# A change to a kernel

A Trainium2 kernel in raw Bass. Each change is traced through the code before it is run; then its result is given, and at the end why.

## The inputs

From the reference program:

~~~python
kernel_name = 'mk_macaron_d1_jaxref_r8_41ccc1'
~~~

The reference program's inputs, by name, type and shape:

~~~text
L0_attn_x: float32 [1, 2048, 128]
L0_attn_W_kv: float32 [128, 32]
L0_attn_g_kv: float32 [32]
L0_attn_W_kdec: float32 [32, 128]
L0_attn_W_vdec: float32 [32, 128]
L0_attn_W_q: float32 [128, 64]
L0_attn_W_qdec: float32 [64, 128]
L0_attn_W_krope: float32 [128, 512]
L0_attn_W_qrope: float32 [64, 512]
L0_attn_W_o: float32 [128, 128]
L0_ffn_Wqkv: float32 [6, 128, 3072]
L0_ffn_q_scale: float32 [6, 64]
L0_ffn_k_scale: float32 [6, 64]
L0_ffn_Wo: float32 [6, 1024, 128]
L0_ffn_ln_g: float32 [6, 128]
L0_ffn_ln_b: float32 [6, 128]
L0_ffn_W1: float32 [6, 128, 682]
L0_ffn_b1: float32 [6, 682]
L0_ffn_W2: float32 [6, 341, 128]
L0_ffn_b2: float32 [6, 128]
~~~

## The kernel

This version passes the check below. Parts that the changes do not touch are left out, as marked.

~~~python
from contextlib import ExitStack
import numpy as np
import concourse.bass as bass
from concourse import mybir
class NormBuffers:
    def __init__(self, M, V, src, xc, sq, ve, rs, dg):
        self.M, self.V, self.src, self.xc, self.sq, self.ve, self.rs, self.dg = M, V, src, xc, sq, ve, rs, dg
ALU = mybir.AluOpType
ACT = mybir.ActivationFunctionType
F32 = mybir.dt.float32
BF16 = mybir.dt.bfloat16
X = mybir.AxisListType.X
P = 128
T = 2048
TILES = T // P
DEPTH = 6
HEADS = 16
DH = 64
WIN = 32
HU = 4
UT = HEADS // HU
UNITS = TILES * UT
KEYS = P + WIN
STRIP = 64
SKEYS = STRIP + WIN
INNER = 341
CH = [(0, 128), (128, 128), (256, 85)]
G = 4
GT = T // G
NEG = -1.0e30
# ... lines 31 to 36 stand in the diff
VR = 8
WA, WF = 16 * 8, 16 * 12
SEMAPHORES = (
    "const_in consts_ready x_in wa_in wf_in"
    " xs_ready tab_ready qk_ready squared summed clamped inv_ready t1_ready t2_ready rotated k_normed"
    " tr_ready tr_read s_ready k_carried maxed negated exped recip_ready weighted pt_ready pt_read v_ready v_read"
    " v_strips_0 v_strips_1 v_strips_2 v_strips_3"
    " o_ready ot_read y_ready x_b_ready"
# ... lines 45 to 54 stand in the diff
    f = np.float32
    half = np.arange(0, DH, 2, dtype=f)
    inv = (f(1.0) / (f(10000.0) ** (half / f(DH)))).astype(f)
    t = np.arange(T, dtype=f)
    fr = (t[:, None] * inv[None, :]).astype(f)
    fr = np.concatenate([fr, fr], -1)
    base = ((half + f(0.4 * DH)) / f(1.4 * DH)).astype(f)
    base = np.concatenate([base, base])
    local = (np.arange(T) % P - P // 2) / (WIN // 2)
# ... lines 64 to 68 left out
    ws = np.stack([gain * sin * sgn * grow, sin * sgn / grow], 1)
    wc = wc.reshape(TILES, P, 2, DH).transpose(1, 0, 2, 3)
    ws = ws.reshape(TILES, P, 2, DH).transpose(1, 0, 2, 3)
# ... lines 72 to 74 left out
    at, js = np.arange(P)[:, None] % STRIP, np.arange(SKEYS)[None, :]
    band = np.where((js >= at) & (js <= at + WIN), 0.0, NEG)
    first = np.where((i < STRIP) & (js < WIN), NEG, band)
    wmask = np.stack([first, band], 1)
    causal = np.where(j <= i, 0.0, NEG)
    inv2 = (1.0 / 10000.0 ** (np.arange(0, RD, 2, dtype=f) / RD)).astype(f)
    fr2 = np.outer(t, inv2).astype(f)
    e2 = np.concatenate([fr2, fr2], -1)
    ac, as_ = np.zeros((P, T)), np.zeros((P, T))
# ... lines 84 to 90 stand in the diff
def macaron_kernel(nc, i, c, out):
    with ExitStack() as ctx:
        def sb(name, shape, dt=F32):
            return ctx.enter_context(nc.sbuf_tensor(name, shape, dt))
        z = {n: ctx.enter_context(nc.semaphore(n)) for n in SEMAPHORES.split()}
        x_res = sb("x_res", [P, T])
        x_a = sb("x_a", [P, 1 + T + P])
        x_b = sb("x_b", [P, 1 + T])
        ident = sb("ident", [P, P])
        ident_h = sb("ident_h", [P, P], BF16)
        wmask = sb("wmask", [P, 2, SKEYS], BF16)
        causal = sb("causal", [P, P], BF16)
# ... lines 103 to 106 left out
        zeros = sb("zeros", [P, P])
        x_dram = i["L0_attn_x"].rearrange("a (n p) d -> p (a n) d", p=P)
        out_dram = out.rearrange("a (n p) d -> p (a n) d", p=P)
        load_input(nc, z, c, x_dram, x_res, x_a, x_b, ident, ident_h, wmask, causal, carry_f, mean_w, ones_w, neg_half, zeros)
        outer_norm(nc, z, "na", 0, x_res, x_a, ident, mean_w, ones_w, neg_half)
        window_stack(nc, z, i, c, 0, G, x_a, x_b, ident, ident_h, wmask, carry_f, mean_w, ones_w, neg_half, zeros)
# ... lines 113 to 120 left out
def load_input(nc, z, c, x_dram, x_res, x_a, x_b, ident, ident_h, wmask, causal, carry_f, mean_w, ones_w, neg_half, zeros):
    with ExitStack() as st:
        x_tok = st.enter_context(nc.sbuf_tensor("x_tok", [P, TILES, P], F32))
        wmask_f = st.enter_context(nc.sbuf_tensor("wmask_f", [P, 2, SKEYS], F32))
        causal_f = st.enter_context(nc.sbuf_tensor("causal_f", [P, P], F32))
        tp = st.enter_context(nc.psum_tensor("turned_in", [P, 2, GT], F32))
# ... lines 127 to 144 left out
        def _(pe):
            pe.wait_ge(z["const_in"], 64)
            for n in range(G):
# ... lines 148 to 150 left out
                for m in range(4):
                    mm = pe.transpose(tp[:, n % 2, m * P:(m + 1) * P], x_tok[:, 4 * n + m, :], ident[:, :])
# ... lines 153 to 166 left out
def norm_var(nc, z, pe, b, mean_w, q, n):
# ... lines 168 to 170 left out
    for m in range(GT // P):
        mm = pe.matmul(b.V[:, m:m + 1], b.sq(n)[:, m * P:(m + 1) * P], mean_w[:, 0:1], start=True, stop=True)
# ... lines 173 to 203 left out
def outer_norm(nc, z, tag, q0, x_res, x_a, ident, mean_w, ones_w, neg_half):
    with ExitStack() as st:
# ... lines 206 to 208 left out
        ps = st.enter_context(nc.psum_tensor(f"{tag}_ps", [P, 2, GT], F32))
# ... lines 210 to 242 left out
def window_stack(nc, z, i, c, k, q0, x_a, x_b, ident, ident_h, wmask, carry_f, mean_w, ones_w, neg_half, zeros):
    with ExitStack() as st:
        def sb(name, shape, dt=F32):
            return st.enter_context(nc.sbuf_tensor(f"{name}_{k}", shape, dt))
# ... lines 247 to 269 left out
        sums = sb("sums", [P, 2, HU])
# ... lines 271 to 281 left out
        ps = st.enter_context(nc.psum_tensor(f"ps_{k}", [P, 8, 512], F32))
# ... lines 283 to 288 left out
        scores = ps[:, 2:4, 0:2 * SKEYS].rearrange("p b (r j) -> p b r j", r=2)
# ... lines 290 to 313 left out
        def _(sp):
# ... lines 315 to 320 left out
            def attention_scales(L):
                for q, name in enumerate(("L0_ffn_q_scale", "L0_ffn_k_scale")):
                    row = i[name][bass.ds(L, 1)]
# ... lines 324 to 392 left out
                        nc.gpsimd.tensor_tensor(rot[:, n % 4], t1[:, n % 2], t2[:, n % 2], ALU.add).then_inc(z["rotated"], 1)
# ... lines 394 to 405 left out
        def _(pe):
            pe.wait_ge(z["consts_ready"], 8 + 4 * (k + 1))
            with pe.Fori(0, DEPTH) as L:
# ... lines 409 to 493 left out
                def up(n, m):
                    j = 3 * n + m
                    lo, w = CH[m]
# ... lines 497 to 527 left out
        def _(act):
            with act.Fori(0, DEPTH) as L:
                def slot(s, pair, part):
# ... lines 531 to 552 left out
                    if live(LAG_S):
# ... lines 554 to 557 left out
                        for h in range(HU):
                            e = nc.scalar.activation(prob[:, n % 2, h, :], scores[:, h % 2, h // 2, :], ACT.Exp, scale=inv[:, n % 4, h:h + 1],
                                                     bias=nmx[:, n % 2, h:h + 1], accum_out=sums[:, n % 2, h:h + 1])
# ... lines 561 to 576 left out
                def gelu(n, m):
# ... lines 578 to 582 left out
                    nc.scalar.activation(f2["gl"][0:w, j % 2, :], ps[0:w, 4 + j % 2, :], ACT.Gelu,
                                         bias=vec[0:w, 6 + m:7 + m]).then_inc(z["gelu_ready"], 1)
# ... lines 585 to 597 left out
        def _(dve):
            with dve.Fori(0, DEPTH) as L:
                def slot(s, pair, part):
# ... lines 601 to 626 left out
                    if live(LAG_Y) and (s - LAG_Y) % UT == UT - 1:
                        dve.wait_ge(z["y_ready"], tiles_out(L, s, pair))
                        tile = pair * 2 + (s - LAG_Y - (UT - 1)) // UT
                        cols = bass.ds(tile * P + 1, P)
# ... lines 631 to 646 left out
                        nc.vector.tensor_reduce(ss[:, s % 2], sq[:, s % 2].rearrange("p (h d) -> p h d", d=DH), X, ALU.add).then_inc(z["summed"], 1)
# ... lines 648 to 685 left out
                    nc.vector.tensor_copy(f2["src"][64:P, n % 2, :], x_b[64:P, n * GT:(n + 1) * GT]).then_inc(z["sh_hi"], 1)
# ... lines 687 to 693 left out
                for n in range(G):
# ... lines 695 to 707 left out
                    cols = slice(1 + n * GT, 1 + (n + 1) * GT)
                    nc.vector.scalar_tensor_tensor(x_a[:, cols], ps[:, 6 + n % 2, :], vec[:, 2:3], x_b[:, cols],
                                                   ALU.add, ALU.add).then_inc(z["x_a_ready"], 1)
def copy_on_pool(nc, dst, src, zeros):
    return nc.gpsimd.tensor_tensor(dst, src, zeros, ALU.add)
def mix(nc, z, k, x_res, x_a):
    with nc.Block() as block:
        @block.vector
        def _(dve):
            nc.vector.scalar_tensor_tensor(x_res[:, :], x_a[:, 1:1 + T], 0.5, x_res[:, :], ALU.mult, ALU.add).then_inc(z["mixed"], 1)
def store_output(nc, z, out_dram, x_res, ident):
    with ExitStack() as st:
        o_tok = st.enter_context(nc.sbuf_tensor("o_tok", [P, TILES, P], F32))
        tp = st.enter_context(nc.psum_tensor("turned_out", [P, 2, GT], F32))
        block = st.enter_context(nc.Block())
        @block.tensor
        def _(pe):
            for n in range(G):
                if n >= 2:
                    pe.wait_ge(z["out_ready"], n - 1)
                for m in range(4):
                    t = 4 * n + m
                    mm = pe.transpose(tp[:, n % 2, m * P:(m + 1) * P], x_res[:, t * P:(t + 1) * P], ident[:, :])
                mm.then_inc(z["out_t_ready"], 1)
# ... lines 732 to 741 left out
            sp.wait_ge(z["stored"], 16 * G)
def latent_attention(nc, z, i, c, x_res, x_a, x_b, ident, ident_h, causal, ones_w, neg_half, zeros):
    VW = CD + 1
    with ExitStack() as st:
        def sb(name, shape, dt=F32):
            return st.enter_context(nc.sbuf_tensor(name, shape, dt))
        wl_kv = sb("wl_kv", [P, KR])
        wl_q = sb("wl_q", [P, QR])
# ... lines 750 to 807 stand in the diff
            sp.dma_start(wl_q[:, :], i["L0_attn_W_q"]).then_inc(z["wl_in"], 16)
            with nc.allow_non_contiguous_dma(reason="a vector onto partitions"):
                sp.dma_start(g_kv[:, :], i["L0_attn_g_kv"].rearrange("(p a) -> p a", a=1)).then_inc(z["wl_in"], 16)
            sp.dma_start(wl_v[:, :], i["L0_attn_W_vdec"]).then_inc(z["wl_in"], 16)
            sp.dma_start(wl_o[:, :], i["L0_attn_W_o"]).then_inc(z["wl_in"], 16)
            sp.dma_start(ac[:, :], c["ac"]).then_inc(z["wl_in"], 16)
            sp.dma_start(as_[:, :], c["as_"]).then_inc(z["wl_in"], 16)
            sp.wait_ge(z["wl_zero"], len(wa))
            hf = RD // 2
            for n, name in (("q", "L0_attn_W_qrope"), ("k", "L0_attn_W_krope")):
                src = i[name].rearrange("p (h d) -> p h d", h=HEADS)
                sp.dma_start(wa[n][:, 0:HEADS, 0:RD], src).then_inc(z["wl_in"], 16)
                sp.dma_start(wa[n + "r"][:, 0:HEADS, 0:hf], src[:, :, hf:RD]).then_inc(z["wl_in"], 16)
# ... lines 821 to 831 stand in the diff
            for n in range(G):
                pool.wait_ge(z["lat_mse"], n + 1)
# ... lines 834 to 869 stand in the diff
                    pe.wait_ge(z["lat_kv"], n)
                    pe.wait_ge(z["lat_q"], n)
                pe.matmul(ps[0:KR, 0, :], wl_kv[:, :], x_a[:, cols], start=True, stop=True)
                pe.matmul(ps[0:QR, 1, :], wl_q[:, :], x_a[:, cols], start=True, stop=True).then_inc(z["lat_ready"], 1)
                pe.wait_ge(z["lat_sq"], n + 1)
                if n >= 1:
                    pe.wait_ge(z["lat_mse"], n)
                    pe.wait_ge(z["lat_kv"], n)
                for m in range(GT // P):
                    mm = pe.matmul(ps[:, 2, m:m + 1], lsq[:, m * P:(m + 1) * P], mean_kv[:, 0:1], start=True, stop=True)
                mm.then_inc(z["lat_ms"], 1)
                pe.wait_ge(z["lat_diag"], n + 1)
                pe.matmul(ps[0:KR, 2, :], ones_w[:, 0:KR], ldg, start=True, stop=True).then_inc(z["lat_rs"], 1)
            for n in range(G):
                pe.wait_ge(z["lat_kv"], n + 1)
                if n >= 2:
# ... lines 886 to 905 stand in the diff
                        pe.matmul(ps[:, 7, :], flat(ws["k"]), x_a[:, cols], start=True, stop=False)
# ... lines 907 to 978 stand in the diff
                    mm = pe.transpose(ps[:, n % 2, m * P:(m + 1) * P], oall[:, 4 * n + m, :], ident[:, :])
                mm.then_inc(z["lo_tr"], 1)
                pe.wait_ge(z["lo_copied"], n + 1)
                if n >= 2:
                    pe.wait_ge(z["lo_added"], n - 1)
                pe.matmul(ps[:, 2 + n % 2, :], wl_o[:, :], lot[:, n % 2, :], start=True, stop=True).then_inc(z["lo_mm"], 1)
        @block.scalar
        def _(act):
            for n in range(G):
                act.wait_ge(z["lat_ready"], n + 1)
                if n >= 1:
# ... lines 990 to 1019 stand in the diff
                cols = slice(n * GT, (n + 1) * GT)
                dve.wait_ge(z["lat_ms"], n + 1)
                if n >= 1:
                    dve.wait_ge(z["lat_pow"], n)
                nc.vector.tensor_scalar(lms[:, :], ps[:, 2, 0:GT // P], RMS_EPS, None, ALU.add).then_inc(z["lat_mse"], 1)
                dve.wait_ge(z["lat_pow"], n + 1)
                if n >= 1:
                    dve.wait_ge(z["lat_rs"], n)
                nc.vector.tensor_tensor(ldg, ident[:, :].unsqueeze(1).to_broadcast([P, GT // P, P]),
                                        lrs[:, :].unsqueeze(2).to_broadcast([P, GT // P, P]), ALU.mult).then_inc(z["lat_diag"], 1)
                dve.wait_ge(z["lat_rs"], n + 1)
# ... lines 1031 to 1118 stand in the diff
                nc.vector.tensor_copy(lot[:, n % 2, :], ps[:, n % 2, :]).then_inc(z["lo_copied"], 1)
                dve.wait_ge(z["lo_mm"], n + 1)
                nc.vector.tensor_tensor(x_res[:, cols], ps[:, 2 + n % 2, :], x_res[:, cols], ALU.add).then_inc(z["lo_added"], 1)
_INS = ["L0_attn_x", "L0_attn_W_kv", "L0_attn_g_kv", "L0_attn_W_kdec", "L0_attn_W_vdec", "L0_attn_W_q", "L0_attn_W_qdec",
        "L0_attn_W_krope", "L0_attn_W_qrope", "L0_attn_W_o", "L0_ffn_Wqkv", "L0_ffn_q_scale", "L0_ffn_k_scale", "L0_ffn_Wo",
        "L0_ffn_ln_g", "L0_ffn_ln_b", "L0_ffn_W1", "L0_ffn_b1", "L0_ffn_W2", "L0_ffn_b2"]
def kernel(**inputs):
    import concourse.bacc as _bacc
    from concourse.bass_utils import run_bass_kernel_spmd as _run
    nc = _bacc.Bacc("TRN2", target_bir_lowering=False, num_devices=1)
    arrays, ins, consts = {}, {}, {}
    for name in _INS:
        a = np.ascontiguousarray(inputs[name])
        arrays[f"in_{name}"] = a
        ins[name] = nc.dram_tensor(f"in_{name}", a.shape, mybir.dt.from_np(a.dtype), kind="ExternalInput").ap()
    for name, a in tables().items():
        arrays[f"const_{name}"] = a
        consts[name] = nc.dram_tensor(f"const_{name}", a.shape, F32, kind="ExternalInput").ap()
    out = nc.dram_tensor("out_0", (1, T, P), F32, kind="ExternalOutput").ap()
# ... lines 1138 to 1140 left out
~~~

## The check

Each version is built for the chip and then run in the instruction-level simulator with its race detector on. The run must end, and the outputs must be finite and agree with the reference within bounds. A version can fail by a data race, a semaphore race, a deadlock, NaN or inf, wrong values, a read of memory that it has not written, or a refusal by the build. The simulator fills memory that was never written with NaN and refuses most reads of bytes that still belong to an earlier tile.

## Change 1, to the kernel above

~~~diff
--- before.py
+++ after.py
@@ -31,6 +31,7 @@
 LN_EPS = 1e-5
 QR, KR, CD, RD = 64, 32, 8, 32
 QD = CD + RD
+QS = QD + 1
 RMS_EPS = 1e-6
 PAIRS = HEADS // 2
 LAG_R, LAG_V, LAG_T, LAG_S, LAG_P, LAG_O, LAG_Y = 1, 1, 2, 3, 4, 5, 7
@@ -45,10 +46,9 @@
     " sh_lo sh_hi mean_ready ln_centred ln_squared var_ready vare_ready pow_ready ln_diag rstd_ready ln_scaled ln_ready"
     " up_ready gelu_ready prod_ready down_ready x_a_ready"
     " xt_ready x_res_ready mixed out_t_ready out_ready stored"
-    " wl_in wl_zero wl_slots lat_ready lat_sq lat_q lat_ms lat_mse lat_pow lat_diag lat_rs lat_spread lat_kv v_mm v_copied"
-    " a_ready b_ready ra_ready rb_ready rope_ready"
-    " q_roped sel_ready sc_ready row_max row_top row_neg row_exp ptl_ready ptl_even ptl_odd pv_part ol_copied ol_summed"
-    " ol_rec ol_normed"
+    " wl_in wl_zero ws_ready vp_ready lat_ready lat_sq lat_q lat_ms lat_mse lat_pow lat_diag lat_rs lat_spread lat_kv v_mm v_copied"
+    " a_ready b_ready ra_ready rb_ready roped sel_ready s_ready_l s_read row_top m_ready m_read"
+    " t_ready exped_l pv_part osb_ready ol_summed ol_rec ol_normed"
     " lo_tr lo_copied lo_mm lo_added"
 )
 def tables():
@@ -84,7 +84,7 @@
     sg2 = np.concatenate([-np.ones(RD // 2), np.ones(RD // 2)])
     for h in range(2):
         ac[64 * h:64 * h + RD] = np.cos(e2).T
-        ac[64 * h + RD:64 * h + QD] = 1.0
+        ac[64 * h + RD:64 * h + QS] = 1.0
         as_[64 * h:64 * h + RD] = (np.sin(e2) * sg2).T
     out = dict(ident=np.eye(P), wc=wc, ws=ws, carry=carry, wmask=wmask, causal=causal, ac=ac, as_=as_)
     return {k: np.ascontiguousarray(v, dtype=f) for k, v in out.items()}
@@ -750,58 +750,59 @@
         g_kv = sb("g_kv", [KR, 1])
         wl_v = sb("wl_v", [KR, P])
         wl_o = sb("wl_o", [P, P])
-        wa = {"q": sb("wa_q", [QR, HEADS + 2, QD]), "qr": sb("wa_qr", [QR, HEADS + 2, QD]), "k": sb("wa_k", [P, HEADS + 2, QD]),
-              "kr": sb("wa_kr", [P, HEADS + 2, QD]), "kc": sb("wa_kc", [KR, HEADS + 2, QD])}
+        wa = {"q": sb("wa_q", [QR, HEADS + 4, QS]), "qr": sb("wa_qr", [QR, HEADS + 4, QS]), "k": sb("wa_k", [P, HEADS + 4, QS]),
+              "kr": sb("wa_kr", [P, HEADS + 4, QS]), "kc": sb("wa_kc", [KR + 1, HEADS + 4, QS])}
         ws = {n: sb("ws_" + n, [t.shape[0], 2, 64]) for n, t in wa.items()}
         mean_kv = sb("mean_kv", [KR, KR])
-        kvc = sb("kvc", [KR, T])
+        kvc = sb("kvc", [KR + 1, T])
         qc = sb("qc", [QR, T])
         lms = sb("lms", [P, GT // P])
         lrs = sb("lrs", [P, GT // P])
         ac = sb("ac", [P, T])
         as_ = sb("as_", [P, T])
-        qm = sb("qm", [P, 2, 2, T])
+        qT = sb("qT", [P, 2, T])
         kT = sb("kT", [P, 2, T])
         ra = sb("ra", [P, 2, GT])
         rb = sb("rb", [P, 2, GT])
         vall = sb("vall", [P, TILES, HEADS + 2, VW])
         vp = sb("vp", [P, 2, 2, TILES, 32])
-        sel = sb("sel", [P, VW])
-        RX = 8
-        prow = sb("prow", [P, RX, GT])
-        ptl = sb("ptl", [P, 4, GT])
-        rpm = sb("rpm", [P, RX, 4])
-        rmx = sb("rmx", [P, RX])
-        rng = sb("rng", [P, RX])
-        osb = sb("osb", [P, 2, P])
-        lrec = sb("lrec", [P, 2, TILES])
-        lsq = prow[0:KR, 0, :]
-        lrb = prow[0:KR, 1, :]
-        ldg = prow[:, 2, :].rearrange("p (m w) -> p m w", w=P)
+        sel = sb("sel", [P, 2, VW])
+        neg_ident = sb("neg_ident", [P, P])
+        ptl = sb("ptl", [P, 4, 2, GT])
+        rpm = sb("rpm", [P, G, 2, 4, 6])
+        rtop = sb("rtop", [P, G, 2 * 4])
+        osb = sb("osb", [P, GT])
+        lrec = sb("lrec", [P, 4, 2])
+        lsq = ptl[0:KR, 0, 0, :]
+        lrb = ptl[0:KR, 0, 1, :]
+        ldg = ptl[:, 1, 0, :].rearrange("p (m w) -> p m w", w=P)
         oall = x_b[:, 1:1 + T].rearrange("p (t d) -> p t d", d=P)
-        lot = ptl[:, 0:2, :]
+        lot = ptl[:, 0, :, :]
         ps = st.enter_context(nc.psum_tensor("ps_l", [P, 8, 512], F32))
         scale = 1.0 / float(np.sqrt(np.float32(QD)))
         WL = 16 * (7 + 8)
-        WS = len(wa) + 2
-        WZ = 2 * len(wa) + 4
-        AHEAD = 4
+        WS, VS = len(wa), 2
+        WZ = 2 * len(wa) + 6
         block = st.enter_context(nc.Block())
-        rows = [(h, r) for h in range(2) for r in range(TILES)]
-        items = [(w, n) for w in ("q", "k") for n in range(G)]
-        quads = [(x, m) for x, (h, r) in enumerate(rows) for m in range(r // 4 + 1)]
-        NQ = len(quads)
-        quad_no = {q: y for y, q in enumerate(quads)}
-        def row_ended(y):
-            return quads[y][0] if 0 <= y < NQ and quads[y][1] == rows[quads[y][0]][1] // 4 else None
-        def width(y):
-            x, m = quads[y]
-            return min(GT, (rows[x][1] + 1) * P - m * GT)
-        def last_quad(x):
-            return quad_no[x, rows[x][1] // 4]
-        def rope_at(y):
-            j, k = divmod(y, NQ // len(items))
-            return (j, "a") if k == 2 else (j, "b") if k == 6 else None
+        first = [0, 3, 10, 21]
+        NI = 36
+        s_items = [(g, *it) for g in range(G)
+                   for it in [("F", 4 * g + t, m) for t in range(4) for m in range(g)] + [("D",), ("A",), ("B",)]]
+        t_items = [(g, *it) for g in range(G) for it in [("F", kt) for kt in range(4 * g)] + [("D",), ("A",), ("B",)]]
+        AHEAD = 18
+        rope_items = [(w, n) for n in range(G) for w in ("q", "k")]
+        NR = len(rope_items)
+        width = {"F": GT, "D": GT, "A": 3 * P, "B": 3 * P}
+        TURN = {4: (0, 2), 19: (0, 3), 22: (1, 0), 29: (1, 1)}
+        SUM = {6: 0, 13: 1, 24: 2}
+        units = [(g, tuple(first[g] + j for j in js)) for g in range(G)
+                 for js in [(2 * u, 2 * u + 1) for u in range(2 * g)] + [(4 * g,), (4 * g + 1, 4 * g + 2)]]
+        def unit_after(t):
+            return next((u for u, (g, js) in enumerate(units) if js[-1] == t - 1), None)
+        def last_unit(u):
+            return u + 1 == len(units) or units[u + 1][0] != units[u][0]
+        def rope_at(t):
+            return (t // 4, "a" if t % 4 == 0 else "b") if t % 2 == 0 and t < 4 * NR else None
         @block.sync
         def _(sp):
             sp.dma_start(wl_kv[:, :], i["L0_attn_W_kv"]).then_inc(z["wl_in"], 16)
@@ -821,11 +822,12 @@
                 sp.dma_start(wa[n + "r"][:, 0:HEADS, hf:RD], src[:, :, 0:hf]).then_inc(z["wl_in"], 16)
             for n, name in (("q", "L0_attn_W_qdec"), ("kc", "L0_attn_W_kdec")):
                 src = i[name].rearrange("p (h d) -> p h d", h=HEADS)
-                sp.dma_start(wa[n][:, 0:HEADS, RD:QD], src).then_inc(z["wl_in"], 16)
+                sp.dma_start(wa[n][0:src.shape[0], 0:HEADS, RD + 1:QS], src).then_inc(z["wl_in"], 16)
         @block.gpsimd
         def _(pool):
             fills = [(t[:, :, :], 0.0) for t in wa.values()] + [(mean_kv[:, :], 1.0 / KR)] + [(t[:, :, :], 0.0) for t in ws.values()]
-            fills += [(vall[:, :, :, :], 1.0)]
+            fills += [(vall[:, :, :, :], 1.0), (wa["kc"][KR:KR + 1, :, RD:RD + 1], 1.0), (kvc[KR:KR + 1, :], 1.0),
+                      (vp[:, :, :, :, :], 0.0), (rpm[:, :, :, :, :], -3.0e38)]
             for n, (t, value) in enumerate(fills):
                 nc.gpsimd.memset(t, value).then_inc(z["wl_zero"], 1)
                 pool.wait_ge(z["wl_zero"], n + 1)
@@ -834,36 +836,41 @@
                 if n >= 1:
                     pool.wait_ge(z["lat_diag"], n)
                 nc.gpsimd.tensor_tensor(lrs[:, :], lms[:, :], neg_half[:, 0:GT // P], ALU.pow).then_inc(z["lat_pow"], 1)
-            nc.gpsimd.memset(qm[:, :, :, :], 0.0).then_inc(z["wl_zero"], 1)
-            nc.gpsimd.memset(vp[:, :, :, :, :], 0.0).then_inc(z["wl_zero"], 1)
-            pool.wait_ge(z["wl_zero"], WZ)
             pool.wait_ge(z["wl_in"], WL)
             pool.wait_ge(z["lat_pow"], G)
             pool.wait_ge(z["v_copied"], G)
-            def pair_slots(pair, b):
+            def pair_weights(pair):
                 for m, n in enumerate(wa):
-                    copy_on_pool(nc, ws[n][:, :, 0:QD], wa[n][:, bass.ds(pair * 2, 2), :],
-                                 zeros[0:wa[n].shape[0], 0:2 * QD].rearrange("p (h d) -> p h d", h=2)).then_inc(z["wl_slots"], 1)
-                    pool.wait_ge(z["wl_slots"], pair * WS + (m + 1))
+                    copy_on_pool(nc, ws[n][:, :, 0:QS], wa[n][:, bass.ds(pair * 2, 2), :],
+                                 zeros[0:wa[n].shape[0], 0:2 * QS].rearrange("p (h d) -> p h d", h=2)).then_inc(z["ws_ready"], 1)
+                    pool.wait_ge(z["ws_ready"], pair * WS + (m + 1))
+            def pair_values(pair, b):
                 for h in range(2):
                     nc.gpsimd.tensor_tensor(vp[:, b, h, :, 0:VW], vall[:, :, bass.ds(pair * 2 + h, 1), :].rearrange("p t a d -> p t (a d)"),
-                                            zeros[:, 0:VW].unsqueeze(1).to_broadcast([P, TILES, VW]), ALU.add).then_inc(z["wl_slots"], 1)
-            def keys(pair, b):
-                for n in range(G):
-                    pool.wait_ge(z["ra_ready"], pair * len(items) + (G + n + 1))
-                    pool.wait_ge(z["rb_ready"], pair * len(items) + (G + n + 1))
-                    nc.gpsimd.tensor_tensor(kT[:, b, n * GT:(n + 1) * GT], ra[:, n % 2, :], rb[:, n % 2, :], ALU.add).then_inc(z["rope_ready"], 1)
-            pair_slots(0, 0)
-            keys(0, 0)
+                                            zeros[:, 0:VW].unsqueeze(1).to_broadcast([P, TILES, VW]), ALU.add).then_inc(z["vp_ready"], 1)
+            def turned(pair, b, j):
+                w, n = rope_items[j]
+                dst = qT if w == "q" else kT
+                pool.wait_ge(z["ra_ready"], pair * NR + (j + 1))
+                pool.wait_ge(z["rb_ready"], pair * NR + (j + 1))
+                nc.gpsimd.tensor_tensor(dst[:, b, n * GT:(n + 1) * GT], ra[:, j % 2, :], rb[:, j % 2, :], ALU.add).then_inc(z["roped"], 1)
+            pair_weights(0)
+            pair_values(0, 0)
+            for j in range(NR):
+                turned(0, 0, j)
+            pair_weights(1)
             with pool.Fori(0, PAIRS // 2) as two:
                 for b in range(2):
-                    pool.wait_ge(z["ol_normed"], two * 2 + (b + 1))
-                    pair_slots(two * 2 + (b + 1), 1 - b)
-                    keys(two * 2 + (b + 1), 1 - b)
+                    for j in range(NR):
+                        turned(two * 2 + (b + 1), 1 - b, j)
+                        if j == 0:
+                            pair_values(two * 2 + (b + 1), 1 - b)
+                    pool.wait_ge(z["b_ready"], (two * 2 + (b + 2)) * NR)
+                    pair_weights(two * 2 + (b + 2))
         @block.tensor
         def _(pe):
             pe.wait_ge(z["wl_in"], WL)
-            pe.wait_ge(z["wl_zero"], WZ - 2)
+            pe.wait_ge(z["wl_zero"], WZ)
             for n in range(G):
                 cols = slice(1 + n * GT, 1 + (n + 1) * GT)
                 if n >= 1:
@@ -886,20 +893,17 @@
                     pe.wait_ge(z["v_copied"], n - 1)
                 for m in range(4):
                     t = 4 * n + m
-                    mm = pe.matmul(ps[:, 4 + n % 2, m * P:(m + 1) * P], kvc[:, t * P:(t + 1) * P], wl_v[:, :], start=True, stop=True)
+                    mm = pe.matmul(ps[:, 4 + n % 2, m * P:(m + 1) * P], kvc[0:KR, t * P:(t + 1) * P], wl_v[:, :], start=True, stop=True)
                 mm.then_inc(z["v_mm"], 1)
             pe.wait_ge(z["v_copied"], G)
-            pe.wait_ge(z["sel_ready"], 1)
+            pe.wait_ge(z["sel_ready"], 3)
             def rope(pair, j, half):
-                w, n = items[j]
-                first = isinstance(pair, int)
+                w, n = rope_items[j]
                 cols = slice(1 + n * GT, 1 + (n + 1) * GT)
                 flat = lambda t: t[:, :, :].rearrange("p h d -> p (h d)")
                 if half == "a":
                     if j == 0:
-                        pe.wait_ge(z["wl_slots"], (pair + 1) * WS)
-                    if j >= 1 or not first:
-                        pe.wait_ge(z["rb_ready"], pair * len(items) + j)
+                        pe.wait_ge(z["ws_ready"], (pair + 1) * WS)
                     if w == "q":
                         mm = pe.matmul(ps[:, 7, :], flat(ws["q"]), qc[:, n * GT:(n + 1) * GT], start=True, stop=True)
                     else:
@@ -907,72 +911,150 @@
                         mm = pe.matmul(ps[:, 7, :], flat(ws["kc"]), kvc[:, n * GT:(n + 1) * GT], start=False, stop=True)
                     mm.then_inc(z["a_ready"], 1)
                 else:
-                    pe.wait_ge(z["ra_ready"], pair * len(items) + (j + 1))
                     if w == "q":
                         mm = pe.matmul(ps[:, 7, :], flat(ws["qr"]), qc[:, n * GT:(n + 1) * GT], start=True, stop=True)
                     else:
                         mm = pe.matmul(ps[:, 7, :], flat(ws["kr"]), x_a[:, cols], start=True, stop=True)
                     mm.then_inc(z["b_ready"], 1)
+            def heads_rows(h):
+                return slice(64 * h, 64 * h + QS)
             def scores(pair, b, y):
-                x, m = quads[y]
-                h, r = rows[x]
-                if y == 0:
-                    pe.wait_ge(z["q_roped"], (pair + 1) * 2 * G)
-                    pe.wait_ge(z["rope_ready"], (pair + 1) * G)
-                if y >= AHEAD:
-                    pe.wait_ge(z["row_exp"], pair * NQ + (y - AHEAD + 1))
-                w = width(y)
-                end = m == r // 4
-                mm = pe.matmul(ps[:, y % 4, 0:w], qm[:, b, h, r * P:(r + 1) * P], kT[:, b, m * GT:m * GT + w],
-                               start=True, stop=not end, skip_group_check=True)
-                if end:
-                    mm = pe.matmul(ps[:, y % 4, w - P:w], ident_h[:, :], causal[:, :], start=False, stop=True, skip_group_check=True)
-                mm.then_inc(z["sc_ready"], 1)
-            def turn(pair, y):
-                pe.wait_ge(z["row_exp"], pair * NQ + (y + 1))
-                if y >= 2:
-                    pe.wait_ge(z["ptl_odd" if y % 2 else "ptl_even"], pair * (NQ // 2) + y // 2)
-                for t in range(width(y) // P):
-                    mm = pe.transpose(ps[:, 4 + y % 2, t * P:(t + 1) * P], prow[:, y % RX, t * P:(t + 1) * P], ident[:, :])
-                mm.then_inc(z["ptl_ready"], 1)
-            def strips_sum(pair, x):
-                w = 32 * min(4, rows[x][1] + 1)
-                pe.wait_ge(z["ol_copied"], pair * len(rows) + (x + 1))
-                pe.matmul(ps[:, 6, P + x * VW:P + (x + 1) * VW], osb[0:w, x % 2, :], sel[0:w, :], start=True, stop=True,
-                          skip_group_check=True).then_inc(z["ol_summed"], 1)
-            def out(pair, b, y):
-                x, m = quads[y]
-                h, r = rows[x]
-                pe.wait_ge(z["ptl_odd" if y % 2 else "ptl_even"], pair * (NQ // 2) + (y // 2 + 1))
-                if y == 0:
-                    pe.wait_ge(z["ol_normed"], pair + 1)
-                elif m == 0:
-                    strips_sum(pair, x - 1)
-                for t in range(4 * m, min(4 * m + 4, r + 1)):
-                    j = t % 4
-                    mm = pe.matmul(ps[32 * j:32 * (j + 1), 6, 0:P], vp[:, b, h, t, :], ptl[:, y % 4, j * P:(j + 1) * P],
-                                   start=(t < 4), stop=(t + 4 > r), skip_group_check=True)
+                g, kind = s_items[y][0:2]
+                if y == first[g]:
+                    pe.wait_ge(z["roped"], pair * NR + 2 * (g + 1))
+                if not isinstance(pair, int) or y >= 1:
+                    pe.wait_ge(z["s_read"], pair * NI + y)
+                if kind == "D":
+                    for h in range(2):
+                        pe.matmul(ps[:, 4 + h, :], ident_h[:, :], causal[:, :].unsqueeze(1).to_broadcast([P, 4, P]),
+                                  start=True, stop=False, skip_group_check=True)
+                    for t in range(4):
+                        for h in range(2):
+                            cols = slice((4 * g + t) * P, (4 * g + t + 1) * P)
+                            mm = pe.matmul(ps[:, 4 + h, t * P:(t + 1) * P], qT[heads_rows(h), b, cols], kT[heads_rows(h), b, cols],
+                                           start=False, stop=True, skip_group_check=True)
+                else:
+                    k0 = s_items[y][3] * GT if kind == "F" else g * GT
+                    parts = {"F": lambda: ((s_items[y][2], 0, GT),), "A": lambda: ((4 * g + 1, 0, P), (4 * g + 2, P, 2 * P)),
+                             "B": lambda: ((4 * g + 3, 0, 3 * P),)}[kind]()
+                    for r, lo, w in parts:
+                        for h in range(2):
+                            mm = pe.matmul(ps[:, 4 + h, lo:lo + w], qT[heads_rows(h), b, r * P:(r + 1) * P], kT[heads_rows(h), b, k0:k0 + w],
+                                           start=True, stop=True, skip_group_check=True)
+                mm.then_inc(z["s_ready_l"], 1)
+            def maxima_turned(pair, g):
+                pe.wait_ge(z["row_top"], pair * G + (g + 1))
+                for t in range(4):
+                    for h in range(2):
+                        mm = pe.matmul(ps[64 * h + RD:64 * h + RD + 1, 7, t * P:(t + 1) * P], rtop[:, g, 4 * h + t:4 * h + t + 1], neg_ident[:, :],
+                                       start=True, stop=True, skip_group_check=True)
+                mm.then_inc(z["m_ready"], 1)
+            def keyed(pair, b, t):
+                g, kind = t_items[t][0:2]
+                if t == first[g]:
+                    pe.wait_ge(z["m_read"], pair * 2 * G + 2 * (g + 1))
+                pe.wait_ge(z["exped_l"], pair * NI + (t + 1))
+                bank = 2 * (t % 2)
+                if kind == "D":
+                    for h in range(2):
+                        pe.matmul(ps[:, bank + h, :], causal[:, :], ident_h[:, :].unsqueeze(1).to_broadcast([P, 4, P]),
+                                  start=True, stop=False, skip_group_check=True)
+                    for n in range(4):
+                        for h in range(2):
+                            cols = slice((4 * g + n) * P, (4 * g + n + 1) * P)
+                            mm = pe.matmul(ps[:, bank + h, n * P:(n + 1) * P], kT[heads_rows(h), b, cols], qT[heads_rows(h), b, cols],
+                                           start=False, stop=True, skip_group_check=True)
+                else:
+                    parts = {"F": lambda: ((t_items[t][2], 0, 0, GT),), "A": lambda: ((4 * g + 1, 2 * P, 0, 2 * P), (4 * g + 2, 3 * P, 2 * P, P)),
+                             "B": lambda: ((4 * g, P, 0, 3 * P),)}[kind]()
+                    for kt, q0, lo, w in parts:
+                        for h in range(2):
+                            mm = pe.matmul(ps[:, bank + h, lo:lo + w], kT[heads_rows(h), b, kt * P:(kt + 1) * P],
+                                           qT[heads_rows(h), b, g * GT + q0:g * GT + q0 + w], start=True, stop=True, skip_group_check=True)
+                mm.then_inc(z["t_ready"], 1)
+            def outputs(pair, b, u):
+                g, js = units[u]
+                pe.wait_ge(z["exped_l"], pair * NI + (js[-1] + 3))
+                if u == 0:
+                    pe.wait_ge(z["vp_ready"], (pair + 1) * VS)
+                if u == 0 or units[u - 1][0] != g:
+                    pe.wait_ge(z["osb_ready"], pair * G + (g + 1))
+                def add(h, kt, j, src, q0, w, start):
+                    strip = 2 * h + kt % 2
+                    return pe.matmul(ps[32 * strip:32 * strip + 32, 6, q0:q0 + w], vp[:, b, h, kt, :], ptl[:, j % 4, h, src:src + w],
+                                     start=start, stop=True, skip_group_check=True)
+                for j in js:
+                    kind = t_items[j][1]
+                    if kind == "F":
+                        kt = t_items[j][2]
+                        for h in range(2):
+                            mm = add(h, kt, j, 0, 0, GT, kt < 2)
+                    elif kind == "D":
+                        if g == 0:
+                            for h in range(2):
+                                pe.matmul(ps[64 * h + 32:64 * h + 64, 6, 0:P], zeros[:, 0:32], ptl[:, j % 4, h, 0:P],
+                                          start=True, stop=True, skip_group_check=True)
+                        for n in range(4):
+                            for h in range(2):
+                                mm = add(h, 4 * g + n, j, n * P, n * P, P, g == 0 and n == 0)
+                    elif kind == "A":
+                        for n, src, w in ((1, 0, 2 * P), (2, 2 * P, P)):
+                            for h in range(2):
+                                mm = add(h, 4 * g + n, j, src, 4 * P - w, w, False)
+                    else:
+                        for h in range(2):
+                            mm = add(h, 4 * g, j, 0, P, 3 * P, False)
                 mm.then_inc(z["pv_part"], 1)
-            for j in range(len(items)):
+            def summed(pair, g):
+                pe.wait_ge(z["osb_ready"], pair * G + (g + 2))
+                for t in range(4):
+                    mm = pe.matmul(ps[:, 7, t * 2 * VW:(t + 1) * 2 * VW], osb[:, t * P:(t + 1) * P], sel[:, :, :],
+                                   start=True, stop=True, skip_group_check=True)
+                mm.then_inc(z["ol_summed"], 1)
+            for j in range(NR):
+                if j >= 1:
+                    pe.wait_ge(z["rb_ready"], j)
                 rope(0, j, "a")
+                pe.wait_ge(z["ra_ready"], j + 1)
                 rope(0, j, "b")
+            for y in range(AHEAD):
+                scores(0, 0, y)
+                if y in (4, 11):
+                    pe.wait_ge(z["rb_ready"], NR)
+                    if y == 11:
+                        pe.wait_ge(z["m_read"], 2)
+                    maxima_turned(0, y // 11)
             with pe.Fori(0, PAIRS // 2) as two:
                 for b in range(2):
                     pair = two * 2 + b
-                    for y in range(AHEAD):
-                        scores(pair, b, y)
-                    for y in range(NQ + 2):
-                        if y + AHEAD < NQ:
-                            scores(pair, b, y + AHEAD)
-                        if y < NQ:
-                            turn(pair, y)
-                        if y >= 2:
-                            out(pair, b, y - 2)
-                        if y < NQ and rope_at(y) is not None:
-                            rope(two * 2 + (b + 1), *rope_at(y))
-                    strips_sum(pair, len(rows) - 1)
-            for n in range(G):
-                pe.wait_ge(z["ol_normed"], PAIRS + 1)
+                    def bank_free(t):
+                        halves = len([x for x in range(t) if rope_at(x)])
+                        turns = [x for x in TURN if x < t]
+                        sums = [x for x in SUM if x < t]
+                        pe.wait_ge(z["ra_ready"], (pair + 1) * NR + (halves + 1) // 2)
+                        pe.wait_ge(z["rb_ready"], (pair + 1) * NR + halves // 2)
+                        pe.wait_ge(z["m_read"], pair * 2 * G + 2 * (2 + len(turns)))
+                        pe.wait_ge(z["ol_normed"], pair * G + (1 + len(sums)))
+                    for t in range(NI):
+                        keyed(pair, b, t)
+                        if rope_at(t):
+                            bank_free(t)
+                            rope(pair + 1, *rope_at(t))
+                        if t in TURN:
+                            bank_free(t + 1 if rope_at(t) else t)
+                            maxima_turned(pair + TURN[t][0], TURN[t][1])
+                        if t in SUM:
+                            bank_free(t + 1 if rope_at(t) else t)
+                            summed(pair, SUM[t])
+                        if unit_after(t) is not None:
+                            outputs(pair, b, unit_after(t))
+                        ahead, y = divmod(t + AHEAD, NI)
+                        scores(pair + ahead, b ^ ahead, y)
+                    outputs(pair, b, len(units) - 1)
+                    bank_free(NI)
+                    summed(pair, G - 1)
+            for n in range(G):
+                pe.wait_ge(z["ol_normed"], PAIRS * G + 1)
                 if n >= 2:
                     pe.wait_ge(z["lo_copied"], n - 1)
                 for m in range(4):
@@ -990,30 +1072,28 @@
                     act.wait_ge(z["lat_ms"], n)
                 nc.scalar.activation(lsq, ps[0:KR, 0, :], ACT.Square).then_inc(z["lat_sq"], 1)
                 nc.scalar.copy(qc[:, n * GT:(n + 1) * GT], ps[0:QR, 1, :]).then_inc(z["lat_q"], 1)
-            def exps(pair, y):
-                x, m = quads[y]
-                act.wait_ge(z["row_neg"], pair * len(rows) + (x + 1))
-                if y >= RX:
-                    act.wait_ge(z["ptl_ready"], pair * NQ + (y - RX + 1))
-                nc.scalar.activation(prow[:, y % RX, 0:width(y)], ps[:, y % 4, 0:width(y)],
-                                     ACT.Exp, bias=rng[:, x % RX:x % RX + 1], scale=scale).then_inc(z["row_exp"], 1)
-            def turned(pair, y):
-                act.wait_ge(z["ptl_ready"], pair * NQ + (y + 1))
-                if y >= 4:
-                    act.wait_ge(z["pv_part"], pair * NQ + (y - 3))
-                nc.scalar.copy(ptl[:, y % 4, 0:width(y)], ps[:, 4 + y % 2, 0:width(y)]).then_inc(z["ptl_even"], 1)
+            act.wait_ge(z["lat_spread"], G)
+            act.wait_ge(z["lat_kv"], G)
+            nc.scalar.copy(ptl[:, 2, 0, 0:1], ident[:, 0:1]).then_inc(z["exped_l"], 1)
+            nc.scalar.copy(ptl[:, 3, 0, 0:1], ident[:, 0:1]).then_inc(z["exped_l"], 1)
+            nc.scalar.copy(osb[:, 0:1], ident[:, 0:1]).then_inc(z["osb_ready"], 1)
+            def exps(pair, t):
+                w = width[t_items[t][1]]
+                bank = 2 * (t % 2)
+                act.wait_ge(z["t_ready"], pair * NI + (t + 1))
+                nc.scalar.activation(ptl[:, t % 4, :, 0:w], ps[:, bank:bank + 2, 0:w], ACT.Exp, scale=scale).then_inc(z["exped_l"], 1)
+            def outputs(pair, u):
+                act.wait_ge(z["pv_part"], pair * len(units) + (u + 1))
+                nc.scalar.copy(osb[:, :], ps[:, 6, :]).then_inc(z["osb_ready"], 1)
             with act.Fori(0, PAIRS // 2) as two:
                 for b in range(2):
                     pair = two * 2 + b
-                    exps(pair, 0)
-                    for y in range(NQ):
-                        early = y + 1 < NQ and last_quad(quads[y + 1][0]) < y + AHEAD
-                        if early:
-                            exps(pair, y + 1)
-                        if y % 2 == 0:
-                            turned(pair, y)
-                        if y + 1 < NQ and not early:
-                            exps(pair, y + 1)
+                    for t in range(NI):
+                        exps(pair, t)
+                        u = unit_after(t)
+                        if u is not None and last_unit(u):
+                            outputs(pair, u)
+                    outputs(pair, len(units) - 1)
         @block.vector
         def _(dve):
             for n in range(G):
@@ -1031,88 +1111,77 @@
                 dve.wait_ge(z["lat_q"], n + 1)
                 nc.vector.tensor_copy(lrb, ps[0:KR, 2, :]).then_inc(z["lat_spread"], 1)
                 dve.wait_ge(z["lat_spread"], n + 1)
-                nc.vector.scalar_tensor_tensor(kvc[:, cols], ps[0:KR, 0, :], g_kv[:, 0:1], lrb, ALU.mult, ALU.mult).then_inc(z["lat_kv"], 1)
+                nc.vector.scalar_tensor_tensor(kvc[0:KR, cols], ps[0:KR, 0, :], g_kv[:, 0:1], lrb, ALU.mult, ALU.mult).then_inc(z["lat_kv"], 1)
             for n in range(G):
                 dve.wait_ge(z["v_mm"], n + 1)
                 nc.vector.tensor_copy(vall[:, 4 * n:4 * n + 4, 0:HEADS, 0:CD],
                                       ps[:, 4 + n % 2, :].rearrange("p (t h d) -> p t h d", t=4, h=HEADS)).then_inc(z["v_copied"], 1)
-            nc.vector.tensor_reduce(sel[:, :], ident[:, :].rearrange("p (j c) -> p c j", j=4)[:, 0:VW, :], X, ALU.add).then_inc(z["sel_ready"], 1)
+            nc.vector.tensor_reduce(sel[:, :, :], ident[:, :].rearrange("p (h j c) -> p h c j", h=2, j=2)[:, :, 0:VW, :], X, ALU.add).then_inc(z["sel_ready"], 1)
+            nc.vector.tensor_scalar(neg_ident[:, :], ident[:, :], -1.0, None, ALU.mult).then_inc(z["sel_ready"], 1)
             nc.vector.memset(lrec[:, :, :], 0.0).then_inc(z["ol_normed"], 1)
             dve.wait_ge(z["wl_zero"], WZ)
-            def rope(pair, b, j, half):
-                w, n = items[j]
+            nc.vector.memset(rtop[:, :, :], 0.0).then_inc(z["sel_ready"], 1)
+            def rope(pair, j, half):
+                n = rope_items[j][1]
                 cols = slice(n * GT, (n + 1) * GT)
                 if half == "a":
-                    if j >= G + 2:
-                        dve.wait_ge(z["rope_ready"], pair * G + (j - G - 1))
-                    elif j >= 2:
-                        dve.wait_ge(z["q_roped"], pair * 2 * G + 2 * (j - 1))
-                    elif not isinstance(pair, int):
-                        dve.wait_ge(z["rope_ready"], pair * G + (j - 1))
-                    dve.wait_ge(z["a_ready"], pair * len(items) + (j + 1))
+                    if j >= 2 or not isinstance(pair, int):
+                        dve.wait_ge(z["roped"], pair * NR + (j - 1))
+                    dve.wait_ge(z["a_ready"], pair * NR + (j + 1))
                     nc.vector.tensor_tensor(ra[:, j % 2, :], ps[:, 7, :], ac[:, cols], ALU.mult).then_inc(z["ra_ready"], 1)
                 else:
-                    dve.wait_ge(z["b_ready"], pair * len(items) + (j + 1))
+                    dve.wait_ge(z["b_ready"], pair * NR + (j + 1))
                     nc.vector.tensor_tensor(rb[:, j % 2, :], ps[:, 7, :], as_[:, cols], ALU.mult).then_inc(z["rb_ready"], 1)
-                    if w == "q":
-                        dve.wait_ge(z["ra_ready"], pair * len(items) + (j + 1))
-                        dve.wait_ge(z["rb_ready"], pair * len(items) + (j + 1))
-                        for h in range(2):
-                            hp = slice(64 * h, 64 * h + 64)
-                            nc.vector.tensor_tensor(qm[hp, b, h, cols], ra[hp, j % 2, :], rb[hp, j % 2, :], ALU.add).then_inc(z["q_roped"], 1)
             def maxima(pair, y):
-                x, m = quads[y]
-                dve.wait_ge(z["sc_ready"], pair * NQ + (y + 1))
-                if m == 0 and x >= RX:
-                    dve.wait_ge(z["row_top"], pair * len(rows) + (x - RX + 1))
-                nc.vector.tensor_reduce(rpm[:, x % RX, m:m + 1], ps[:, y % 4, 0:width(y)], X, ALU.max).then_inc(z["row_max"], 1)
-                if row_ended(y) is None:
-                    return
-                dve.wait_ge(z["row_max"], pair * NQ + (y + 1))
-                if x >= RX:
-                    dve.wait_ge(z["row_neg"], pair * len(rows) + (x - RX + 1))
-                nc.vector.tensor_reduce(rmx[:, x % RX:x % RX + 1], rpm[:, x % RX, 0:m + 1], X, ALU.max).then_inc(z["row_top"], 1)
-                dve.wait_ge(z["row_top"], pair * len(rows) + (x + 1))
-                if x >= RX:
-                    dve.wait_ge(z["row_exp"], pair * NQ + (last_quad(x - RX) + 1))
-                nc.vector.tensor_scalar(rng[:, x % RX:x % RX + 1], rmx[:, x % RX:x % RX + 1], -scale, None, ALU.mult).then_inc(z["row_neg"], 1)
-            def turned(pair, y):
-                dve.wait_ge(z["ptl_ready"], pair * NQ + (y + 1))
-                if y >= 4:
-                    dve.wait_ge(z["pv_part"], pair * NQ + (y - 3))
-                nc.vector.tensor_copy(ptl[:, y % 4, 0:width(y)], ps[:, 4 + y % 2, 0:width(y)]).then_inc(z["ptl_odd"], 1)
-            def outputs(pair, x):
-                w = 32 * min(4, rows[x][1] + 1)
-                dve.wait_ge(z["pv_part"], pair * NQ + (last_quad(x) + 1))
-                if x >= 2:
-                    dve.wait_ge(z["ol_summed"], pair * len(rows) + (x - 1))
-                nc.vector.tensor_copy(osb[0:w, x % 2, :], ps[0:w, 6, 0:P]).then_inc(z["ol_copied"], 1)
-            def norm(pair):
-                both = ps[:, 6, P:P + len(rows) * VW].rearrange("p (h t d) -> p h t d", h=2, d=VW)
-                dve.wait_ge(z["ol_summed"], (pair + 1) * len(rows))
-                dve.wait_ge(z["ol_normed"], pair + 1)
-                nc.vector.reciprocal(lrec[:, :, :], both[:, :, :, CD:VW].rearrange("p h t a -> p h (t a)")).then_inc(z["ol_rec"], 1)
-                dve.wait_ge(z["ol_rec"], pair + 1)
-                nc.vector.tensor_tensor(oall[:, :, bass.ds(pair * 2 * CD, 2 * CD)].rearrange("p t (h d) -> p h t d", h=2), both[:, :, :, 0:CD],
-                                        lrec[:, :, :].unsqueeze(3).to_broadcast([P, 2, TILES, CD]), ALU.mult).then_inc(z["ol_normed"], 1)
-            for j in range(len(items)):
-                rope(0, 0, j, "a")
-                rope(0, 0, j, "b")
+                g, kind = s_items[y][0:2]
+                dve.wait_ge(z["s_ready_l"], pair * NI + (y + 1))
+                if kind == "F":
+                    r, m = s_items[y][2:4]
+                    e = nc.vector.tensor_reduce(rpm[:, g, :, r % 4, m], ps[:, 4:6, :], X, ALU.max)
+                elif kind == "D":
+                    e = nc.vector.tensor_reduce(rpm[:, g, :, :, 4], ps[:, 4:6, :].rearrange("p h (t k) -> p h t k", k=P), X, ALU.max)
+                elif kind == "A":
+                    nc.vector.tensor_reduce(rpm[:, g, :, 1, 5], ps[:, 4:6, 0:P], X, ALU.max)
+                    e = nc.vector.tensor_reduce(rpm[:, g, :, 2, 5], ps[:, 4:6, P:3 * P], X, ALU.max)
+                else:
+                    e = nc.vector.tensor_reduce(rpm[:, g, :, 3, 5], ps[:, 4:6, 0:3 * P], X, ALU.max)
+                e.then_inc(z["s_read"], 1)
+                if kind == "B":
+                    dve.wait_ge(z["s_read"], pair * NI + (y + 1))
+                    nc.vector.tensor_reduce(rtop[:, g, :], rpm[:, g].rearrange("p h t s -> p (h t) s"), X, ALU.max).then_inc(z["row_top"], 1)
+            def maxima_turned(pair, b, g):
+                dve.wait_ge(z["m_ready"], pair * G + (g + 1))
+                for h in range(2):
+                    row = slice(64 * h + RD, 64 * h + RD + 1)
+                    nc.vector.tensor_copy(qT[row, b, g * GT:(g + 1) * GT], ps[row, 7, :]).then_inc(z["m_read"], 1)
+            def norm(pair, g):
+                both = ps[:, 7, 0:4 * 2 * VW].rearrange("p (t h d) -> p t h d", h=2, d=VW)
+                dve.wait_ge(z["ol_summed"], pair * G + (g + 1))
+                dve.wait_ge(z["ol_normed"], pair * G + (g + 1))
+                nc.vector.reciprocal(lrec[:, :, :], both[:, :, :, CD:VW].rearrange("p t h a -> p t (h a)")).then_inc(z["ol_rec"], 1)
+                dve.wait_ge(z["ol_rec"], pair * G + (g + 1))
+                nc.vector.tensor_tensor(oall[:, 4 * g:4 * g + 4, bass.ds(pair * 2 * CD, 2 * CD)].rearrange("p t (h d) -> p t h d", h=2),
+                                        both[:, :, :, 0:CD], lrec[:, :, :].unsqueeze(3).to_broadcast([P, 4, 2, CD]), ALU.mult).then_inc(z["ol_normed"], 1)
+            for j in range(NR):
+                rope(0, j, "a")
+                rope(0, j, "b")
+            for y in range(AHEAD):
+                maxima(0, y)
+                if y in (4, 11):
+                    maxima_turned(0, 0, y // 11)
             with dve.Fori(0, PAIRS // 2) as two:
                 for b in range(2):
                     pair = two * 2 + b
-                    for y in range(AHEAD):
-                        maxima(pair, y)
-                    for y in range(NQ + 2):
-                        if y + AHEAD < NQ:
-                            maxima(pair, y + AHEAD)
-                        if y < NQ and y % 2:
-                            turned(pair, y)
-                        if row_ended(y - 2) is not None:
-                            outputs(pair, row_ended(y - 2))
-                        if y < NQ and rope_at(y) is not None:
-                            rope(two * 2 + (b + 1), 1 - b, *rope_at(y))
-                    norm(pair)
+                    for t in range(NI):
+                        if rope_at(t):
+                            rope(pair + 1, *rope_at(t))
+                        if t in TURN:
+                            maxima_turned(pair + TURN[t][0], b ^ TURN[t][0], TURN[t][1])
+                        if t in SUM:
+                            norm(pair, SUM[t])
+                        ahead, y = divmod(t + AHEAD, NI)
+                        maxima(pair + ahead, y)
+                    norm(pair, G - 1)
             for n in range(G):
                 cols = slice(n * GT, (n + 1) * GT)
                 dve.wait_ge(z["lo_tr"], n + 1)
~~~

### Trace

1. The hunks in order.
 - Constants: `QS = QD + 1` = 41.
 - Semaphores: some of the old latent names go; `ws_ready`, `vp_ready`, `roped`, `s_ready_l`, `s_read`, `m_ready`, `m_read`, `t_ready`, `exped_l`, `osb_ready` come.
 - `tables`: `ac` gets ones in rows 64h+32 to 64h+40.
 - Buffers: `wa` gets 20 heads by 41, `kvc` and `wa["kc"]` get a 33rd partition, `qT` replaces `qm`, `ptl` grows, `prow` goes, and `rpm`, `rtop`, `osb`, `sel`, `neg_ident` are new or reshaped. Schedule tables `TURN`, `SUM`, `units`, `AHEAD = 18` come.
 - Sync: decode weights land at columns 33:41.
 - Pool: 16 fills, `pair_weights`, `pair_values`, `turned`.
 - PE: row scores in banks 4 and 5, key-major scores in banks 0 to 3, output in bank 6, rope, maxima and sums in bank 7 behind `bank_free`.
 - ACT: dummies, `exps`, `outputs`.
 - DVE: `maxima`, `maxima_turned`, `norm`.

2. Counts. `fills` holds 5 + 1 + 5 + 1 + 2 + 2 = 16 entries, and `WZ` = 2*5 + 6 = 16. `s_items` per g has 4g + 3 entries: 3, 7, 11, 15, so starts 0, 3, 10, 21 and total 36, matching `first` and `NI`. `t_items` has the same lengths. `pair_weights` reaches pair 9 (two = 3, b = 1), `ds(18, 2)`, inside 20. `pair_values` reaches pair 8, head 17, inside 18. These close.

3. Is the maximum row sound? `wa["kc"][KR:KR + 1, :, RD:RD + 1]` = 1 times `kvc[KR:KR + 1, :]` = 1 gives kT row 64h+32 = 1, because `ac` is 1 and `as_` is 0 there. The q weight column 32 stays 0, so qT row 32 starts at 0 and is later overwritten with `-rtop` by `maxima_turned`. The fills at partition 32 start on a quadrant boundary, and the DMAs take `0:src.shape[0]`, so they do not touch that row. `rpm` slots that no item writes hold -3.0e38. This closes.

4. PSUM flags. For item D, `ident_h` with start=True clears and fills all of bank 4+h, then the q·k pieces add with start=False. The pieces of items A, B and F each have start=True and nothing accumulates across them. The two heads use different row tiles (0 and 64) but separate banks, `4 + h` or `bank + h`, so the row-tile collision that the Trainium skill's PSUM page warns of is not set up. The output matmuls put four strips at partitions 0, 32, 64, 96 of bank 6, each contracting all 128 rows. This closes.

5. Space. `qm` took 4*2048*4 = 32 KiB per partition and `qT` takes 16; `prow` (16 KiB) goes and `ptl` gains 8. The large terms shrink, so no sum is needed.

6. Startup of the banks. `keyed` at t waits `exped_l` >= pair*36 + t + 1. With the two dummy copies, that means items up to t-2 have been read, which is the last user of bank pair `2 * (t % 2)`. The dummies come after `lat_spread` and `lat_kv` reach G, so the aliases `lsq`, `lrb`, `ldg` in `ptl` are finished with. This closes.

7. Prologue on PE and DVE. PE issues `scores(0, 0, y)` for y = 0..17, each y >= 1 waiting `s_read` >= y; DVE's `maxima(0, y)` supplies it. At y = 4 PE issues `maxima_turned(0, 0)`; row_top for g = 0 comes at y = 2. At y = 11 PE waits `m_read` >= 2 and issues `maxima_turned(0, 1)`; g = 1 ends at y = 9. DVE mirrors both at the same y, each adding 2 to `m_read` (one per head). On entering the loop, `m_read` ends at exactly 4 and `ol_normed` is 1 from the `lrec` memset. No stall here.

8. First loop trips, pair 0. t = 0: `keyed` passes (`m_read` >= 2); `rope_at(0)` = (0, "a"), and `bank_free(0)` wants `ra_ready` >= 8, `rb_ready` >= 8, `m_read` >= 2*(2 + 0) = 4, `ol_normed` >= 1. All are reachable. `scores(0, 0, 18)` follows. t = 2: rope (0, "b"), halves = 1, `ra_ready` >= 9, supplied by DVE at its t = 0. `scores(0, 0, 20)` is g = 2's B, so DVE raises `row_top` to 3 at its t = 2. t = 3 adds y = 21, group 3, needing `roped` >= 8, which is already there.

9. Trip t = 4. `rope_at(4)`: 4 is even and below 4*8, so it is (1, "a"). The first call `bank_free(4)` counts TURN keys below 4: none, so `m_read` >= 4 passes. The rope matmul is issued. Then `if t in TURN:` holds (4 maps to (0, 2)), and the line is `bank_free(t + 1 if rope_at(t) else t)`, that is `bank_free(5)`. Does the shift by one only add the rope half? `halves` counts 0, 2, 4, giving `ra_ready` >= 10 and `rb_ready` >= 9, as intended. But `turns = [x for x in TURN if x < t]` with t = 5 also contains 4 itself. The wait becomes `m_read` >= 0 + 2*(2 + 1) = 6.

10. Who can raise `m_read` from 4 to 6? Only DVE's `maxima_turned(0, b, 2)`, whose first line is `dve.wait_ge(z["m_ready"], pair * G + (g + 1))` = 3. `m_ready` is 2 after the prologue. The third increment comes from PE's `maxima_turned(pair + TURN[t][0], TURN[t][1])`, the instruction directly after the blocked wait. PE waits for `m_read` 6, DVE waits for `m_ready` 3, and each belongs to the other's next instruction. No other engine increments either name. DVE gets past `rope(1, 1, "a")` and stops at that wait; Pool and ACT run out of inputs.

11. Could some surplus increment satisfy it? Each turn adds 2 to `m_read`, and the prologue runs only two turns (y = 4 and 11). The memset on `sel_ready` uses another name. So the value stays 4 and the cycle is certain on every schedule.

12. The same shape at t = 6: `SUM` has key 6, and `rope_at(6)` = (1, "b"), so `bank_free(7)` would want `ol_normed` >= 1 + 1 = 2 before `summed(0, 0)` that leads to it. That is a second self-wait, reached later. Keys 19, 29 and 13 are odd, so `rope_at` is None and they use `bank_free(t)` correctly; 22 and 24 are even and have the fault too.

13. Anything earlier that fails? The A item's first reduce has no increment, but it and the following reduce run in order on VectorE's strict FIFO, and the `rtop` reduce waits on `s_read` of the later B item. `causal[:, :].unsqueeze(1).to_broadcast([P, 4, P])` as a moving operand into 512 columns has the three-dimensional form that `ldg` has in the `lat_rs` matmul. The single-row copies in `maxima_turned` start at partitions 32 and 96 on both sides. The Pool operands are all in SBUF. `vp` is rewritten only after `rb_ready` of the next pair, which PE reaches after the previous reads. No earlier fault is seen.

14. Weighing: the self-wait in `bank_free(5)` at t = 4 of pair 0 is certain and met first, with the one at t = 6 behind it. A build refusal or an earlier race stays only possible, and no line shows one. The forecast is a hang, with PE waiting for `m_read` 6 and DVE for `m_ready` 3.

Verdict before the run: it deadlocks (chance of passing: 3 in 100).

### Result

The version deadlocked.

~~~text
DeadlockException: Deadlock detected!
simulate(): machine quiescent with 9 timeline(s) still parked — deadlock:
  Core 0: DVE waits for PE, PE waits for DVE.
  The program has branches, so an instruction said to be still to come may never run.
  Core 0: DVE is stuck at I-5931 (TensorCopy, kernel.py:1156): m_ready (Sem185) is 2 and must be >= 3. PE I-3977 (Matmult, kernel.py:949) would add 1, but comes 9 instructions after I-3966, where PE is stuck; 7 more instructions would add to it.
  Core 0: PE is stuck at I-3966 (EventSemaphore, just before kernel.py:949): m_read (Sem186) is 4 and must be >= 6. DVE I-5931 (TensorCopy, kernel.py:1156) would add 1, but DVE is stuck at it; 15 more instructions would add to it.
  Core 0: SP is stuck at I-6505 (EventSemaphore, just after kernel.py:825): barrier_Pool_Activation_PE_DVE_SP_release (Sem97) is 0 and must be >= 1. PL I-6508 (EventSemaphore, just before kernel.py:197) would add 4, but comes 84 instructions after I-3433, where PL is stuck; 4 more instructions would add to it.
  Core 0: ACT is stuck at I-5436 (Activation, kernel.py:1084): t_ready (Sem187) is 5 and must be >= 6. PE I-3845 (Matmult, kernel.py:965) adds 1 on each pass of its loop, and PE is stuck in that loop at I-3966; 71 more instructions would add 
~~~

## Trying a fix

Steps 9 and 10 found it: at t = 4 `bank_free(5)` counts TURN key 4 itself, so PE wants `m_read` 6 at 4, while DVE wants `m_ready` 3 at 2. A repair counts the same trip's rope half alone. Step 12's keys 6, 22 and 24 need it too.

~~~diff
--- before.py
+++ after.py
@@ -1028,6 +1028,6 @@
                 for b in range(2):
                     pair = two * 2 + b
-                    def bank_free(t):
-                        halves = len([x for x in range(t) if rope_at(x)])
+                    def bank_free(t, own=0):
+                        halves = len([x for x in range(t + own) if rope_at(x)])
                         turns = [x for x in TURN if x < t]
                         sums = [x for x in SUM if x < t]
@@ -1042,8 +1042,8 @@
                             rope(pair + 1, *rope_at(t))
                         if t in TURN:
-                            bank_free(t + 1 if rope_at(t) else t)
+                            bank_free(t, 1)
                             maxima_turned(pair + TURN[t][0], TURN[t][1])
                         if t in SUM:
-                            bank_free(t + 1 if rope_at(t) else t)
+                            bank_free(t, 1)
                             summed(pair, SUM[t])
                         if unit_after(t) is not None:
~~~

At t = 4 the wait becomes `m_read` 4 with `ra_ready` 10 and `rb_ready` 9; at t = 6 `ol_normed` 1 suffices. TURN and SUM share no key, and bank 7's previous reader is still awaited. `bank_free(NI)` wants `m_read` 12 and `ol_normed` 4 in pair 0, both supplied. Recounted slot reuse in `ptl`, `osb`, `vp` and `qT` holds. The remaining risk is a race or wrong value in loop code that had not yet run. Chance of passing: 82 in 100.

The patched version passed the check.

The run confirms that the loops now end within bounds; the patched version was not run on a chip. It cures the fault without extra order: `turns` and `sums` leave out the current key, while `halves` keeps the rope half just issued. No overlap and no part of the change is given up. Odd keys wait as before. The `summed` call passed only together with the other, so no run shows that line alone.

## Why change 1 failed

The rule comes from the code: a wait cannot be met by an increment that depends on a later instruction of the same queue. Before the change there was no `bank_free`; `rope` waited directly for reads of matmuls that PE had already issued. A chip would hang too (not run); the Trainium skill's page on debugging hangs lists unsatisfiable semaphore waits as a cause.

The trace in hindsight. The forecast before the first run was right, by the true cause: step 9 decided it, and steps 10 and 11 closed the cycle.

One slip, in step 10: "the instruction directly after the blocked wait" is false, and so is "each belongs to the other's next instruction". `m_read` 6 needs both of DVE's copies. The increment of `m_ready` sits on the last of eight matmuls, which the message places 9 instructions after the blocked wait. The cycle stands.

Step 12's further self-waits recount correctly: t = 6 wants `ol_normed` 2 with 1 present, t = 22 wants `m_read` 10 with 8, and t = 24 wants `ol_normed` 4 with 3. No run reached these; the patched version lacks all three. The result settles step 14's doubt about a build refusal, since the program was built and ran.

To carry over. When one argument of a wait helper feeds several counts, and a call shifts it for one of them, recompute every threshold at that call and check that none includes an event that depends on an instruction after the wait in the same queue.
